# Expert-output scatters to DRAM: completion semaphores and the number in flight

A Trainium2 kernel in raw Bass, reviewed for correctness before it was run.

## The reference

~~~python
import numpy as np
import jax
import jax.numpy as jnp
def _softmax(x, axis=-1):
    return jax.nn.softmax(x, axis=axis)
def _gelu(x):
    return jax.nn.gelu(x, approximate=True)
def _silu(x):
    return jax.nn.silu(x)
def _sigmoid(x):
    return jax.nn.sigmoid(x)
def _layernorm(x, axis=-1, eps=1e-05):
    m = jnp.mean(x, axis=axis, keepdims=True)
    v = jnp.var(x, axis=axis, keepdims=True)
    return (x - m) / jnp.sqrt(v + eps)
def _scatter_add(tgt, idx, src, axis=0):
    return tgt.at[idx].add(src)
def _segment_sum(src, seg, n):
    return jax.ops.segment_sum(src, seg, n)
kernel_name = 'mk_xattn_ffn_d2_seqx_r8_188b6d'
def setup_inputs(seed: int=0):
    np.random.seed(seed)
    _w = jnp.asarray
    def _rec_inputs():
        import jax
        import jax.numpy as jnp
        _rk = jax.random.key(seed)
        x = -0.000125 + 0.9999 * jax.random.normal(jax.random.fold_in(_rk, 1), (4, 256, 256), jnp.float32)
        _lenS = 256 - jax.random.randint(jax.random.fold_in(_rk, 7), (4,), 0, max(1, 256 // 4) + 1, jnp.int32)
        _lenS2 = 256 - jax.random.randint(jax.random.fold_in(_rk, 8), (4,), 0, max(1, 256 // 4) + 1, jnp.int32)
        itok_BxS_13_99985 = jax.random.randint(jax.random.fold_in(_rk, 11), (4, 256), 13, 99986, jnp.int32)
        _ctx_2048P = jax.random.normal(jax.random.fold_in(_rk, 12), (4, 16, 256), jnp.float32)
        _ctx_2048c = jax.random.dirichlet(jax.random.fold_in(_rk, 512), 0.3 * jnp.ones((16,), jnp.float32), (4, 256))
        _ctx_2048t = jnp.einsum('bsk,bkd->bsd', _ctx_2048c, _ctx_2048P)
        _ctx_2048t = _ctx_2048t * jax.lax.rsqrt(jnp.mean(jnp.square(_ctx_2048t)) + 1e-12) * 0.953939
        ctx_2048 = 6.82029e-06 + 0.0200006 * (_ctx_2048t + 0.3 * jax.random.normal(jax.random.fold_in(_rk, 612), (4, 256, 256), jnp.float32))
        return (x, itok_BxS_13_99985, ctx_2048)
    x, itok_BxS_13_99985, ctx_2048 = _rec_inputs()
    def _L0_xattn_setup():
        import jax, jax.numpy as jnp
        import numpy as np
        B, S, D = (4, 512, 256)
        E = 4
        F = 1024 // E
        VOCAB = 12500
        key = jax.random.key(seed)
        k1, k2, k3, k4, k5 = jax.random.split(key, 5)
        hidden_states = jax.random.normal(k1, (B, S, D), dtype=jnp.float32)
        token_ids = jax.random.randint(k2, (B, S), 0, VOCAB, dtype=jnp.int64)
        Wg = jax.random.normal(k3, (E, F, D), dtype=jnp.float32) * 0.02
        Wu = jax.random.normal(k4, (E, F, D), dtype=jnp.float32) * 0.02
        Wd = jax.random.normal(k5, (E, D, F), dtype=jnp.float32) * 0.02
        return {'hidden_states': hidden_states, 'token_ids': token_ids, 'Wg': Wg, 'Wu': Wu, 'Wd': Wd}
    _L0_xattn_all = _L0_xattn_setup()
    _L0_xattn_in = {k: v for k, v in _L0_xattn_all.items() if k in ()}
    del _L0_xattn_all
    def _L0_ffn_setup():
        import jax, jax.numpy as jnp
        import numpy as np
        B, S, HID = (2, 256, 256)
        NUM_HEADS = 16
        HEAD_DIM = HID // NUM_HEADS
        NUM_EXPERTS = 8
        TOP_K = 2
        INTER = 512
        EPS = 1e-05
        def _rmsnorm(x, w, eps=EPS):
            return x * jax.lax.rsqrt(jnp.mean(x * x, axis=-1, keepdims=True) + eps) * w
        def _moe(x_flat, Wr, Wg, Wu, Wd):
            T = x_flat.shape[0]
            logits = x_flat @ Wr.T
            top_logits, top_idx = jax.lax.top_k(logits, TOP_K)
            probs = jax.nn.softmax(top_logits, axis=-1)
            cw = jnp.zeros((T, NUM_EXPERTS), x_flat.dtype)
            cw = cw.at[jnp.arange(T)[:, None], top_idx].add(probs)
            hg = jnp.einsum('eih,th->eti', Wg, x_flat)
            hu = jnp.einsum('eih,th->eti', Wu, x_flat)
            y = jnp.einsum('ehi,eti->eth', Wd, jax.nn.silu(hg) * hu)
            return jnp.einsum('eth,te->th', y, cw)
        key = jax.random.key(seed)
        ks = jax.random.split(key, 12)
        sd_h = 1.0 / np.sqrt(HID)
        sd_i = 1.0 / np.sqrt(INTER)
        return {'x': jax.random.normal(ks[0], (B, S, HID), jnp.float32), 'Wq': jax.random.normal(ks[1], (HID, HID), jnp.float32) * sd_h, 'Wk': jax.random.normal(ks[2], (HID, HID), jnp.float32) * sd_h, 'Wv': jax.random.normal(ks[3], (HID, HID), jnp.float32) * sd_h, 'Wo': jax.random.normal(ks[4], (HID, HID), jnp.float32) * sd_h, 'w_ln1': jnp.ones((HID,), jnp.float32), 'w_ln2': jnp.ones((HID,), jnp.float32), 'Wr': jax.random.normal(ks[5], (NUM_EXPERTS, HID), jnp.float32) * sd_h, 'Wg': jax.random.normal(ks[6], (NUM_EXPERTS, INTER, HID), jnp.float32) * sd_h, 'Wu': jax.random.normal(ks[7], (NUM_EXPERTS, INTER, HID), jnp.float32) * sd_h, 'Wd': jax.random.normal(ks[8], (NUM_EXPERTS, HID, INTER), jnp.float32) * sd_i}
    _L0_ffn_all = _L0_ffn_setup()
    _L0_ffn_in = {k: v for k, v in _L0_ffn_all.items() if k in ('Wq', 'Wk', 'Wv', 'Wo', 'w_ln1', 'w_ln2', 'Wr', 'Wg', 'Wu', 'Wd')}
    del _L0_ffn_all
    def _L1_xattn_setup():
        import jax, jax.numpy as jnp
        import numpy as np
        B_DIM, T_DIM, C_DIM = (16, 128, 256)
        def _wkv(w, u, k, v):
            Bn, Tn, Cn = k.shape
            NEG_INF = jnp.float32(-1e+38)
            def step(carry, kv_t):
                p, q, o = carry
                kt, vt = kv_t
                no = jnp.maximum(o, u + kt)
                A = jnp.exp(o - no)
                E = jnp.exp(u + kt - no)
                y = (A * p + E * vt) / (A * q + E)
                no2 = jnp.maximum(w + o, kt)
                A2 = jnp.exp(w + o - no2)
                E2 = jnp.exp(kt - no2)
                return ((A2 * p + E2 * vt, A2 * q + E2, no2), y)
            init = (jnp.zeros((Bn, Cn), k.dtype), jnp.zeros((Bn, Cn), k.dtype), jnp.full((Bn, Cn), NEG_INF, k.dtype))
            kT = jnp.moveaxis(k, 1, 0)
            vT = jnp.moveaxis(v, 1, 0)
            _, yT = jax.lax.scan(step, init, (kT, vT))
            return jnp.moveaxis(yT, 0, 1)
        key = jax.random.key(seed)
        k1, k2, k3, k4 = jax.random.split(key, 4)
        w = -jnp.exp(jax.random.normal(k1, (C_DIM,), jnp.float32))
        u = jax.random.normal(k2, (C_DIM,), jnp.float32)
        k = jax.random.normal(k3, (B_DIM, T_DIM, C_DIM), jnp.float32)
        v = jax.random.normal(k4, (B_DIM, T_DIM, C_DIM), jnp.float32)
        return {'B': B_DIM, 'T': T_DIM, 'C': C_DIM, 'w': w, 'u': u, 'k': k, 'v': v}
    _L1_xattn_all = _L1_xattn_setup()
    _L1_xattn_in = {k: v for k, v in _L1_xattn_all.items() if k in ('w', 'u')}
    del _L1_xattn_all
    def _L1_ffn_setup():
        import jax, jax.numpy as jnp
        import numpy as np
        EPS = 1e-05
        def activation_quant(x):
            scale = 127.0 / jnp.clip(jnp.max(jnp.abs(x), axis=-1, keepdims=True), EPS, None)
            return jnp.clip(jnp.round(x * scale), -128.0, 127.0) / scale
        def weight_quant(w):
            scale = 1.0 / jnp.clip(jnp.mean(jnp.abs(w)), EPS, None)
            return jnp.clip(jnp.round(w * scale), -1.0, 1.0) / scale
        def bitlinear(x, w):
            xq = x + jax.lax.stop_gradient(activation_quant(x) - x)
            wq = w + jax.lax.stop_gradient(weight_quant(w) - w)
            return jnp.einsum('bsd,hd->bsh', xq, wq)
        key = jax.random.key(seed)
        k1, k2, k3 = jax.random.split(key, 3)
        B, S, D, H = (4, 256, 256, 1024)
        x = jax.random.normal(k1, (B, S, D), dtype=jnp.float32)
        w1 = jax.random.normal(k2, (H, D), dtype=jnp.float32) * 0.02
        w2 = jax.random.normal(k3, (D, H), dtype=jnp.float32) * 0.02
        return {'x': x, 'w1': w1, 'w2': w2}
    _L1_ffn_all = _L1_ffn_setup()
    _L1_ffn_in = {k: v for k, v in _L1_ffn_all.items() if k in ('w1', 'w2')}
    del _L1_ffn_all
    return {'x': x, 'itok_BxS_13_99985': itok_BxS_13_99985, 'ctx_2048': ctx_2048, 'L0_ffn_Wq': _L0_ffn_in['Wq'], 'L0_ffn_Wk': _L0_ffn_in['Wk'], 'L0_ffn_Wv': _L0_ffn_in['Wv'], 'L0_ffn_Wo': _L0_ffn_in['Wo'], 'L0_ffn_w_ln1': _L0_ffn_in['w_ln1'], 'L0_ffn_w_ln2': _L0_ffn_in['w_ln2'], 'L0_ffn_Wr': _L0_ffn_in['Wr'], 'L0_ffn_Wg': _L0_ffn_in['Wg'], 'L0_ffn_Wu': _L0_ffn_in['Wu'], 'L0_ffn_Wd': _L0_ffn_in['Wd'], 'L1_xattn_w': _L1_xattn_in['w'], 'L1_xattn_u': _L1_xattn_in['u'], 'L1_ffn_w1': _L1_ffn_in['w1'], 'L1_ffn_w2': _L1_ffn_in['w2']}
def reference(x, itok_BxS_13_99985, ctx_2048, L0_ffn_Wq, L0_ffn_Wk, L0_ffn_Wv, L0_ffn_Wo, L0_ffn_w_ln1, L0_ffn_w_ln2, L0_ffn_Wr, L0_ffn_Wg, L0_ffn_Wu, L0_ffn_Wd, L1_xattn_w, L1_xattn_u, L1_ffn_w1, L1_ffn_w2):
    import jax
    import jax.numpy as jnp
    def _L0_xattn_ref(hidden_states, token_ids, Wg, Wu, Wd):
        import jax, jax.numpy as jnp
        import numpy as np
        B, S, D = (4, 512, 256)
        E = 4
        F = 1024 // E
        VOCAB = 12500
        tokens_per_expert = VOCAB // E
        tid = jnp.clip(token_ids, 0, VOCAB - 1)
        expert_ids = jnp.minimum(tid // tokens_per_expert, E - 1)
        out = jnp.zeros_like(hidden_states)
        for e in range(E):
            g = jax.nn.silu(jnp.einsum('bsd,fd->bsf', hidden_states, Wg[e]))
            u = jnp.einsum('bsd,fd->bsf', hidden_states, Wu[e])
            y = jnp.einsum('bsf,df->bsd', g * u, Wd[e])
            out = jnp.where((expert_ids == e)[..., None], y, out)
        return out
    def _L0_ffn_ref(x, Wq, Wk, Wv, Wo, w_ln1, w_ln2, Wr, Wg, Wu, Wd):
        import jax, jax.numpy as jnp
        import numpy as np
        B, S, HID = (2, 256, 256)
        NUM_HEADS = 16
        HEAD_DIM = HID // NUM_HEADS
        NUM_EXPERTS = 8
        TOP_K = 2
        INTER = 512
        EPS = 1e-05
        def _rmsnorm(x, w, eps=EPS):
            return x * jax.lax.rsqrt(jnp.mean(x * x, axis=-1, keepdims=True) + eps) * w
        def _moe(x_flat, Wr, Wg, Wu, Wd):
            T = x_flat.shape[0]
            logits = x_flat @ Wr.T
            top_logits, top_idx = jax.lax.top_k(logits, TOP_K)
            probs = jax.nn.softmax(top_logits, axis=-1)
            cw = jnp.zeros((T, NUM_EXPERTS), x_flat.dtype)
            cw = cw.at[jnp.arange(T)[:, None], top_idx].add(probs)
            hg = jnp.einsum('eih,th->eti', Wg, x_flat)
            hu = jnp.einsum('eih,th->eti', Wu, x_flat)
            y = jnp.einsum('ehi,eti->eth', Wd, jax.nn.silu(hg) * hu)
            return jnp.einsum('eth,te->th', y, cw)
        b, s, hid = x.shape
        residual = x
        xn = _rmsnorm(x, w_ln1)
        q = (xn @ Wq.T).reshape(b, s, NUM_HEADS, HEAD_DIM)
        k = (xn @ Wk.T).reshape(b, s, NUM_HEADS, HEAD_DIM)
        v = (xn @ Wv.T).reshape(b, s, NUM_HEADS, HEAD_DIM)
        scale = 1.0 / np.sqrt(HEAD_DIM)
        attn = jnp.einsum('bqhd,bkhd->bhqk', q, k) * scale
        causal = jnp.tril(jnp.ones((s, s), bool))
        attn = jnp.where(causal[None, None], attn, -jnp.inf)
        attn = jax.nn.softmax(attn, axis=-1)
        h = jnp.einsum('bhqk,bkhd->bqhd', attn, v).reshape(b, s, hid)
        x = residual + h @ Wo.T
        residual = x
        xn = _rmsnorm(x, w_ln2)
        moe_out = _moe(xn.reshape(-1, hid), Wr, Wg, Wu, Wd).reshape(b, s, hid)
        return residual + moe_out
    def _L1_xattn_ref(B, T, C, w, u, k, v):
        import jax, jax.numpy as jnp
        import numpy as np
        B_DIM, T_DIM, C_DIM = (16, 128, 256)
        def _wkv(w, u, k, v):
            Bn, Tn, Cn = k.shape
            NEG_INF = jnp.float32(-1e+38)
            def step(carry, kv_t):
                p, q, o = carry
                kt, vt = kv_t
                no = jnp.maximum(o, u + kt)
                A = jnp.exp(o - no)
                E = jnp.exp(u + kt - no)
                y = (A * p + E * vt) / (A * q + E)
                no2 = jnp.maximum(w + o, kt)
                A2 = jnp.exp(w + o - no2)
                E2 = jnp.exp(kt - no2)
                return ((A2 * p + E2 * vt, A2 * q + E2, no2), y)
            init = (jnp.zeros((Bn, Cn), k.dtype), jnp.zeros((Bn, Cn), k.dtype), jnp.full((Bn, Cn), NEG_INF, k.dtype))
            kT = jnp.moveaxis(k, 1, 0)
            vT = jnp.moveaxis(v, 1, 0)
            _, yT = jax.lax.scan(step, init, (kT, vT))
            return jnp.moveaxis(yT, 0, 1)
        return _wkv(w, u, k, v)
    def _L1_ffn_ref(x, w1, w2):
        import jax, jax.numpy as jnp
        import numpy as np
        EPS = 1e-05
        def activation_quant(x):
            scale = 127.0 / jnp.clip(jnp.max(jnp.abs(x), axis=-1, keepdims=True), EPS, None)
            return jnp.clip(jnp.round(x * scale), -128.0, 127.0) / scale
        def weight_quant(w):
            scale = 1.0 / jnp.clip(jnp.mean(jnp.abs(w)), EPS, None)
            return jnp.clip(jnp.round(w * scale), -1.0, 1.0) / scale
        def bitlinear(x, w):
            xq = x + jax.lax.stop_gradient(activation_quant(x) - x)
            wq = w + jax.lax.stop_gradient(weight_quant(w) - w)
            return jnp.einsum('bsd,hd->bsh', xq, wq)
        h = bitlinear(x, w1)
        h = jax.nn.gelu(h, approximate=False)
        return bitlinear(h, w2)
    x = x + _L0_xattn_ref(_layernorm(x, axis=-1), itok_BxS_13_99985, ctx_2048, ctx_2048, ctx_2048)
    x = x + _L0_ffn_ref(_layernorm(x, axis=-1), L0_ffn_Wq, L0_ffn_Wk, L0_ffn_Wv, L0_ffn_Wo, L0_ffn_w_ln1, L0_ffn_w_ln2, L0_ffn_Wr, L0_ffn_Wg, L0_ffn_Wu, L0_ffn_Wd)
    x = x + _L1_xattn_ref(4, 256, 256, L1_xattn_w, L1_xattn_u, _layernorm(x, axis=-1), ctx_2048)
    x = x + _L1_ffn_ref(_layernorm(x, axis=-1), L1_ffn_w1, L1_ffn_w2)
    return x
_drawn_inputs = setup_inputs
def setup_inputs(seed=0):
    import zlib
    import numpy as np
    out = dict(_drawn_inputs(seed))
    spreads = {'L0_ffn_w_ln1': (1.0, 0.2), 'L0_ffn_w_ln2': (1.0, 0.2)}
    factors = {}
    for name, (base, spread) in spreads.items():
        noise = np.random.default_rng([zlib.crc32(name.encode()), seed]).standard_normal(out[name].shape)
        drawn = base * np.exp(spread * noise) if base else spread * noise
        out[name] = jnp.asarray(drawn.astype(out[name].dtype))
    for name, factor in factors.items():
        out[name] = (out[name] * factor).astype(out[name].dtype)
    return out
~~~

## The kernel before

This version passed the check below.

Parts that the change does not touch are left out, as marked.

~~~python
import concourse.bass as bass
from concourse import mybir
from contextlib import ExitStack
def mixed_block_kernel(nc, x, ids, ctx_t, wqkv_t, wo_t, wr_t, wexp, ln1, ln2, ln2_col, decay, decay_row, bonus, w1_t, w2_t, out):
    F = mybir.dt.float32
    R = mybir.dt.float32r
    BF = mybir.dt.bfloat16
    I32 = mybir.dt.int32
    U32 = mybir.dt.uint32
    ALU = mybir.AluOpType
    ACT = mybir.ActivationFunctionType
    AX = mybir.AxisListType.X
    P = 128
    D = 256
    KC = D // P
    N = x.shape[0]
    NT = N // P
    B = 4
    S = N // B
    TB = S // P
    NE_A = ctx_t.shape[1]
    H = 16
    HD = D // H
    NE = wexp.shape[0]
    INTER = 512
    IC = INTER // P
    WE = wexp.shape[2]
    NSLOT = (2 * N + NE * (P - 1)) // P
    NSE = NSLOT + NSLOT % 2
    F1 = w1_t.shape[2]
    FC = F1 // P
    EPS = 1e-5
    MAGIC = 12582912.0
    BIG = 1e30
    ctx = ExitStack()
    with ctx:
        base = ctx.enter_context(ExitStack())
        def sb(scope, name, shape, dt=F):
            return scope.enter_context(nc.sbuf_tensor(name, shape, dt))
        def sem(name):
            return ctx.enter_context(nc.semaphore(name))
# ... lines 42 to 117 left out
        YB = 4
# ... lines 119 to 124 left out
        RING = 3
# ... lines 126 to 149 left out
        CLEAR = 832 - 4 * 3 * P
        E_RING = 8
# ... lines 152 to 176 left out
        slot_val = sb(scope_m, "slot_val", [P, 2, NT, 2, NSE], BF)
        xg = sb(scope_m, "xg", [P, NSLOT, D])
        xg_hi = sb(scope_m, "xg_hi", [P, 2, KC, P], R)
        xg_lo = sb(scope_m, "xg_lo", [P, 2, KC, P], R)
# ... lines 181 to 188 left out
        E_MAX = 1e18
        Q_FIRST = 1e-15
        H_AHEAD = 3
        H_BUF = 3
# ... lines 193 to 199 left out
        q_h = sb(scope_c, "q_h", [P, H_BUF, D])
        q_ht = sb(scope_c, "q_ht", [P, 2, KC, P], BF)
        q_g = sb(scope_c, "q_g", [P, 3, F1])
        q_gt = sb(scope_c, "q_gt", [P, 2, FC, P], BF)
        q_top = sb(scope_c, "q_top", [P, NT, 2])
        q_unit = sb(scope_c, "q_unit", [P, NT, 2])
        q_inv = sb(scope_c, "q_inv", [P, NT, 2])
        q_deq = sb(scope_c, "q_deq", [P, NT, 2])
        x_out = sb(scope_c, "x_out", [P, 2, D])
        scope_c.close()
        bank = [ctx.enter_context(nc.psum_tensor(f"bank{i}", [P, 512], F)) for i in range(8)]
        qk_dram = nc.dram_tensor("qk_dram", (B, 2, 2, P, KC * S), F, kind="Internal").ap()
        xn_dram = nc.dram_tensor("xn_dram", (N, D), F, kind="Internal").ap()
        y_dram = nc.dram_tensor("y_dram", (2 * N + NSE * P, D), F, kind="Internal").ap()
        in_x = [sem(f"in_x{i}") for i in range(3)]
        in_small = sem("in_small")
        in_ids = sem("in_ids")
        in_ctx = [sem(f"in_ctx{c}") for c in range(2)]
        in_attn_w = sem("in_attn_w")
        in_ffn_w = sem("in_ffn_w")
        in_expert = [sem(f"in_expert{i}") for i in range(RING)]
        split_u = sem("split_u")
        split_d = sem("split_d")
        in_rest = [sem(f"in_rest{i}") for i in range(RING)]
        consts = sem("consts")
        pool_chain = sem("pool_chain")
        dve_chain = sem("dve_chain")
        stats_in = [sem(f"stats_in{i}") for i in range(5)]
        rstd_in = [sem(f"rstd_in{i}") for i in range(5)]
        ctx_hi_in = sem("ctx_hi_in")
        ctx_lo_in = sem("ctx_lo_in")
        w_tot = sem("w_tot")
        wqkv_scaled = sem("wqkv_scaled")
        wr_scaled = sem("wr_scaled")
        a_h_in = sem("a_h_in")
        a_tr = sem("a_tr")
        a_hi_in = sem("a_hi_in")
        a_lo_in = sem("a_lo_in")
        a_up = sem("a_up")
        a_u_in = sem("a_u_in")
        a_sig_in = sem("a_sig_in")
        a_act_in = sem("a_act_in")
        a_tr2 = sem("a_tr2")
        a_hi2_in = sem("a_hi2_in")
        a_lo2_in = sem("a_lo2_in")
        a_down = sem("a_down")
        emask_in = sem("emask_in")
        a_u0 = sem("a_u0")
        a_y01 = sem("a_y01")
        a_y_in = sem("a_y_in")
        a_x = sem("a_x")
        b_xn = sem("b_xn")
        b_tr = sem("b_tr")
        b_ht = sem("b_ht")
        b_qk = sem("b_qk")
        b_hi = sem("b_hi")
        b_lo = sem("b_lo")
        parts_out = [sem(f"parts_out{b}") for b in range(B)]
        pack_in = [sem(f"pack_in{b}") for b in range(B)]
        pack_ones = sem("pack_ones")
        b_v = sem("b_v")
        b_vaug = sem("b_vaug")
        s_done = sem("s_done")
        max_done = sem("max_done")
        nm_tr = sem("nm_tr")
        nm_row = sem("nm_row")
        nm_in = [sem(f"nm_in{g}") for g in range(2 * B)]
        st_done = sem("st_done")
        exp_done = sem("exp_done")
        av_done = sem("av_done")
        o_copied = sem("o_copied")
        ep_ot = sem("ep_ot")
        ep_h = sem("ep_h")
        ep_ht = sem("ep_ht")
        ep_htc = sem("ep_htc")
        ep_wo = sem("ep_wo")
        ep_xn = sem("ep_xn")
        ep_lg = sem("ep_lg")
        ep_lgc = sem("ep_lgc")
        c_sum = sem("c_sum")
        c_x = sem("c_x")
        xn_out = [sem(f"xn_out{i}") for i in range(2)]
        gate_d = sem("gate_d")
        gate_e = sem("gate_e")
        route_in = sem("route_in")
        last_res = sem("last_res")
        route_mm = sem("route_mm")
        wo_mm = sem("wo_mm")
        wo_in = sem("wo_in")
        w_ready = sem("w_ready")
        GATHERS = 4
        IN_FLIGHT = 2
        xg_in = [sem(f"xg_in{i}") for i in range(GATHERS)]
        m_tr = sem("m_tr")
        m_xhi = sem("m_xhi")
        m_xlo = sem("m_xlo")
        m_g = sem("m_g")
        m_u = sem("m_u")
        m_sil = sem("m_sil")
        m_act = sem("m_act")
        m_at = sem("m_at")
        m_ahi = sem("m_ahi")
        m_alo = sem("m_alo")
        m_y = sem("m_y")
        m_yc = sem("m_yc")
        y_out = sem("y_out")
        yc_in = [sem(f"yc_in{i}") for i in range(YB)]
        c_h = sem("c_h")
        d_hn = sem("d_hn")
        c_tr = sem("c_tr")
        c_first = sem("c_first")
        wkv_row = sem("wkv_row")
        c_e = sem("c_e")
        c_f = sem("c_f")
        c_ev = sem("c_ev")
        c_pq = sem("c_pq")
        c_ytr = sem("c_ytr")
        c_ln = sem("c_ln")
        c_guess = sem("c_guess")
        d_inv_h = sem("d_inv_h")
        d_inv_g = sem("d_inv_g")
        d_deq_h = sem("d_deq_h")
        d_deq_g = sem("d_deq_g")
        d_hr = sem("d_hr")
        d_htr = sem("d_htr")
        d_htc = sem("d_htc")
        d_up = sem("d_up")
        d_gelu = sem("d_gelu")
        d_gr = sem("d_gr")
        d_gtr = sem("d_gtr")
        d_gtc = sem("d_gtc")
        d_down = sem("d_down")
        d_out = sem("d_out")
        out_done = [sem(f"out_done{i}") for i in range(2)]
        block = ctx.enter_context(nc.Block())
        NP = B * H // 2
        HP = H // 2
        HH = HP // 2
        MAX_ROW = 4 * HD - 1
        LEAD = 8
        FRONT = 6
        NM_AT = {max(2, HH * g - 3): g for g in range(1, 2 * B)}
        P_AT = {4: 6, 6: 7}
        W_LOAD_AT, W_ABS_AT, W_MEAN_AT, W_QUANT_AT = 1, 3, 8, 9
        W_UP = 2 * KC * INTER
        W_PIECES = 6
        GATHER_FIRST = NSLOT - W_PIECES
        EP_OT, EP_HT, EP_WO, EP_ADD, EP_RMS = 1, 2, 3, 4, 6
        V_AT = 6
        TWO_BANKS = V_AT + LEAD
        LAST_OUT = 3
        ROUTE_PICKED, ROUTE_ROW, ROUTE_VAL, ROUTE_TOK, ROUTE_POS = 1, 2, 4, 7, 8
        RANKED, SLOTTED = 1, 2
        WO_TURNED, WO_JOINED = 1, 2
        W_DIAG, W_SUMMED, W_SCALED, W_RESIDUAL, W_DONE = 1, 2, 3, 4, 5
        RESIDUAL_AT = {17: (0, 1), 18: (2, 3), 19: (4, 5), 20: (6, 7)}
        DIAG_AT = {0: range(0, 6), 1: range(6, 12), 2: range(12, 16)}
        EP_X, EP_Y, EP_Z = 0, 1, 7
        def rows_at(m):
            first, end = ((min(i + LEAD + 1, FRONT + 2 * (i + 1)) if i >= 0 else FRONT) for i in (max(m, 0) - 1, m))
            return range(first, min(end, NP))
        def row_banks(r):
            return bank[0:2] if r < TWO_BANKS and r % 2 == 0 else bank[2:4]
        def row_bank_free(r):
            return 2 * (r - 1) if r < TWO_BANKS else 2 * r
        def where(n):
            return n // H, n % H
        def ep_batch(m, at):
            b, hp = m // HP, m % HP
            return b - 1 if b >= 1 and hp == at else None
        def quad_at(m):
            g = m // 2 - 1
            return g if m % 2 == 0 and 0 <= g < NP // 2 else None
        KEY_BANK = [4, 5, 7, 3]
        SUM_BANK = [0, 1, 2, 3, 7, 0, 1, 3]
        AHEAD_H = 4
        EXP_BANK = [6, 2, 6, 2]
        def slot_onehot(engine, c):
            return engine.tensor_tensor(slot_oh[:, c, :, :], iota_p[:, :].unsqueeze(1).to_broadcast([P, NT, P]),
                                        pos_sf[:, 1, c, :].unsqueeze(2).to_broadcast([P, NT, P]), ALU.is_equal)
        def max_bank(g):
            return bank[5] if g == 0 else bank[EP_Z]
        def out_of(i):
            if i < NT - TB:
                return bank[(EP_X, EP_Y)[i % TB]][:, 0:D]
            return bank[(EP_X, LAST_OUT)[i % TB]][:, 0:D]
        def logits_of(i):
            if i < NT - TB:
                return bank[(EP_X, EP_Y)[i % TB]][:, D:D + NE]
            return bank[EP_Y][:, i % TB * NE:(i % TB + 1) * NE]
        def values_of(b):
            return ctx_sb[:, :, b * S:(b + 1) * S]
        def ctx_half(c):
            return slice(c * NE_A * D // 2, (c + 1) * NE_A * D // 2)
        wo_turned = qk_parts[:, 0, 0, :, :].rearrange("p k n -> p (k n)").bitcast(F)
        def sum_of(i):
            return bank[SUM_BANK[i]][:, 0:D]
        def keys_of(b):
            return bank[KEY_BANK[b]][:, :].rearrange("p (k t) -> p k t", k=KC)
        @block.sync
        def _(sp):
            xv = x.rearrange("(i p) d -> p i d", p=P)
            sp.dma_start(x_sb[:, 0:2, :], xv[:, 0:2, :]).then_inc(in_x[0], 16)
            for c in range(2):
                sp.dma_start(ctx_sb[:, :, ctx_half(c)], ctx_t.rearrange("(k p) e f -> p k (e f)", p=P)[:, :, ctx_half(c)])\
                    .then_inc(in_ctx[c], 16)
            sp.dma_start(ids_sb[:, :], ids).then_inc(in_ids, 16)
            for u, tiles in ((1, slice(2, 4)), (2, slice(4, NT))):
                sp.dma_start(x_sb[:, tiles, :], xv[:, tiles, :]).then_inc(in_x[u], 16)
            for dst, src in ((ln1_sb, ln1), (ln2_row, ln2.to_broadcast([P, D])), (ln2_sb, ln2_col), (decay_sb, decay), (w_row, decay_row), (bonus_sb, bonus)):
                sp.dma_start(dst[:, :], src).then_inc(in_small, 16)
            sp.dma_start(wqkv[:, :, 0:3 * D], wqkv_t.rearrange("(k p) n -> p k n", p=P)).then_inc(in_attn_w, 16)
            sp.dma_start(wo[:, :, 0:D], wo_t.rearrange("(k p) n -> p k n", p=P)).then_inc(in_attn_w, 16)
            sp.dma_start(wr, wr_t.rearrange("(k p) n -> p k n", p=P)).then_inc(in_attn_w, 16)
            def load_expert(e):
                r = e % RING
                sp.dma_start(we_lo[:, r * WE:r * WE + W_UP].bitcast(F), wexp[e][:, 0:W_UP]).then_inc(in_expert[r], 16)
                sp.dma_start(we_lo[:, r * WE + W_UP:(r + 1) * WE].bitcast(F), wexp[e][:, W_UP:WE])\
                    .then_inc(in_rest[r], 16)
            for e in range(RING - 1):
                load_expert(e)
            def load_pack(b):
                sp.wait_ge(parts_out[b], 32)
                if b == 3:
                    sp.wait_ge(st_done, H)
                else:
                    sp.wait_ge(pack_ones, 2 * (b + 1) if b < 2 else 8)
                for qk, pack, order in ((0, q_pack, (0, 1, 0)), (1, k_pack, (0, 0, 1))):
                    for odd in range(2):
                        for c, part in enumerate(order):
                            rows = slice(64 * odd + c, 64 * odd + 4 * HD, 4)
                            src = qk_dram[b, qk, part].rearrange("(o d c) (k n) -> o d (c k) n", o=2, d=HD, k=KC)[odd]
                            sp.dma_start(pack[b][rows, :, :].bitcast(F), src).then_inc(pack_in[b], 16)
            def store_parts(b):
                for qk in range(2):
                    sp.wait_ge(b_lo, 2 * b + qk + 1)
                    sp.dma_start(qk_dram[b, qk].rearrange("l p (k n) -> p l k n", k=KC),
                                 qk_parts[:, qk, :, :, :].bitcast(F)).then_inc(parts_out[b], 16)
            def store_max(g):
                sp.wait_ge(nm_row, g + 1)
                for odd in range(2):
                    r0 = 64 * odd + MAX_ROW
                    sp.dma_start(q_pack[g // 2][r0:r0 + 1, g % 2 * HH:(g % 2 + 1) * HH, :].bitcast(F),
                                 negmax_t[odd:H // 2:2, g % 2, :].bitcast(F)).then_inc(nm_in[g], 16)
            def store_x2(i):
                sp.wait_ge(ep_xn, i + 1)
                sp.dma_start(xn_dram[i * P:(i + 1) * P, :], x2_n[:, i % 2, :]).then_inc(xn_out[i % 2], 16)
            store_parts(0)
            load_pack(0)
            store_parts(1)
            load_pack(1)
            store_max(0)
            store_parts(2)
            store_max(1)
            load_pack(2)
            store_max(2)
            store_parts(3)
            store_max(3)
            load_pack(3)
            store_max(4)
            for i in range(TB):
                store_x2(i)
            sp.wait_ge(st_done, 2 * H)
            load_expert(RING - 1)
            store_max(5)
            for i in range(TB, 2 * TB):
                store_x2(i)
            store_max(6)
            store_max(7)
            for i in range(2 * TB, NT):
                store_x2(i)
            sp.wait_ge(b_v, B)
            sp.wait_ge(m_y, W_LOAD_AT + 1)
            sp.dma_start(w1_raw.rearrange("p (k n) -> p k n", k=KC), w1_t.rearrange("k p n -> p k n")).then_inc(in_ffn_w, 16)
            sp.wait_ge(parts_out[B - 1], 32)
            sp.dma_start(w2_raw.rearrange("p (k n) -> p k n", k=FC), w2_t.rearrange("k p n -> p k n")).then_inc(in_ffn_w, 16)
            sp.wait_ge(route_in, ROUTE_POS)
            for e in range(RING, NE):
                done = sp.value_load(incl_i[0:1, e - RING:e - RING + 1], min_val=0, max_val=NSLOT)
                sp.wait_ge(m_y, done + 1)
                load_expert(e)
            sp.wait_ge(w_ready, W_DONE)
            sp.wait_ge(y_out, 16 * NSLOT)
            for i in range(NT):
                if i >= YB:
                    sp.wait_ge(c_sum, i - YB + 1)
                src = y_dram[0:2 * N, :].rearrange("(c t p) d -> t p c d", c=2, p=P)[i]
                sp.dma_start(yc[:, i % YB, :, :], src).then_inc(yc_in[i % YB], 16)
            for i in range(NT):
                sp.wait_ge(d_out, i + 1)
                sp.dma_start(out[i * P:(i + 1) * P, :], x_out[:, i % 2, :]).then_inc(out_done[i % 2], 16)
            for u in range(2):
                sp.wait_ge(out_done[u], 16 * (NT // 2))
        @block.gpsimd
        def _(pool):
            g = nc.gpsimd
            chain = [0]
            def link(ins):
                chain[0] += 1
                ins.then_inc(pool_chain, 1)
                pool.wait_ge(pool_chain, chain[0])
            def rsqrt(kind, i):
                pool.wait_ge(stats_in[kind], i + 1)
                link(g.tensor_scalar(rs_tmp[:, kind, i, 0:1], mv[:, kind, i, 1:2], EPS, 1.0, ALU.add, ALU.mult))
                return g.tensor_tensor(rs[:, kind, i:i + 1], rs_tmp[:, kind, i, 0:1], neghalf[:, 0:1], ALU.pow)
            link(g.memset(neghalf[:, :], -0.5))
            link(g.memset(ident[:, :], 0.0))
            g.affine_select(out=ident[:, :], in_=ident[:, :], compare_op=ALU.not_equal, fill=1.0,
                            base=0, pattern=[[-1, P]], channel_multiplier=1).then_inc(consts, 1)
            for i in range(2):
                rsqrt(0, i).then_inc(rstd_in[0], 1)
            g.memset(ones_f[:, :], 1.0)
            g.memset(ones_b[:, :], 1.0)
            g.memset(earlier[:, :], 1.0)
            g.memset(ident_b[:, :], 0.0)
            g.memset(causal[:, :], 0.0)
            g.memset(causal_t[:, :], 0.0)
            g.memset(picked[:, :, :], 0.0)
            link(g.memset(zero8[:, :], 0.0))
            def pack_fill(b):
                g.memset(q_pack[b][:, :, :].bitcast(F), 0.0).then_inc(pack_ones, 1)
                g.memset(k_pack[b][:, :, :].bitcast(F), 1.0).then_inc(pack_ones, 1)
            pack_fill(0)
            for i in range(2, NT):
                rsqrt(0, i).then_inc(rstd_in[0], 1)
            g.affine_select(out=ident_b[:, :], in_=ident_b[:, :], compare_op=ALU.not_equal, fill=1.0,
                            base=0, pattern=[[-1, P]], channel_multiplier=1)
            g.affine_select(out=earlier[:, :], in_=earlier[:, :], compare_op=ALU.is_gt, fill=0.0,
                            base=0, pattern=[[1, P]], channel_multiplier=-1)
            for c in (0, 2):
                g.affine_select(out=causal_t[:, c * P:(c + 1) * P], in_=causal_t[:, c * P:(c + 1) * P],
                                compare_op=ALU.is_ge, fill=-BIG, base=0, pattern=[[1, P]], channel_multiplier=-1)
            link(g.affine_select(out=causal[:, P:2 * P], in_=causal[:, P:2 * P], compare_op=ALU.is_ge,
                                 fill=-BIG, base=0, pattern=[[-1, P]], channel_multiplier=1))
            pool.sem_inc(consts, 1)
            pool.wait_ge(in_attn_w, 48)
            pool.wait_ge(in_small, 96)
            for k in range(KC):
                last = g.tensor_scalar(wqkv[:, k, 0:3 * D], wqkv[:, k, 0:3 * D], ln1_sb[:, k:k + 1], 1.0, ALU.mult, ALU.mult)
            last.then_inc(wqkv_scaled, 1)
            for k in range(KC):
                last = g.tensor_scalar(wr[:, k, :], wr[:, k, :], ln2_sb[:, k:k + 1], 1.0, ALU.mult, ALU.mult)
            last.then_inc(wr_scaled, 1)
            pack_fill(1)
            for i in range(NT):
                pool.wait_ge(a_y_in, i + 1)
                link(g.tensor_tensor(x_sb[:, i, :], x_sb[:, i, :], a_y[:, i % 2, 0, :], ALU.add))
                g.tensor_tensor(x_sb[:, i, :], x_sb[:, i, :], a_y[:, i % 2, 1, :], ALU.add).then_inc(a_x, 1)
                if i == NT - 1:
                    pool.wait_ge(a_down, 2 * NT)
                    g.memset(v_aug[:, 0, :, :, :], 1.0).then_inc(pack_ones, 1)
                pool.wait_ge(stats_in[1], i + 1)
                g.tensor_scalar(rs_tmp[:, 1, i, 0:1], mv[:, 1, i, 1:2], EPS, 1.0, ALU.add, ALU.mult)
                link(g.tensor_scalar(rs_tmp[:, 1, i, 1:2], mv[:, 1, i, 1:2], 1.0 + EPS, EPS * EPS, ALU.mult, ALU.add))
                g.tensor_tensor(rs_b[:, i, :], rs_tmp[:, 1, i, 0:2], neghalf[:, :], ALU.pow).then_inc(rstd_in[1], 1)
            pool.wait_ge(b_xn, NT)
            g.memset(v_aug[:, 1, :, :, :], 1.0).then_inc(pack_ones, 1)
            pack_fill(2)
            g.memset(magic[:, 0:1], MAGIC)
            g.memset(magic[:, 1:2], MAGIC - 1.0)
            g.iota(iota_p[:, :], pattern=[[1, P]], base=0, channel_multiplier=0,
                   allow_small_or_imprecise_dtypes=True)
            g.iota(iota_e[:, :, :], pattern=[[0, NT], [1, NE]], base=0, channel_multiplier=0,
                   allow_small_or_imprecise_dtypes=True)
            g.iota(thresh[:, :, :], pattern=[[0, NE], [P, NT]], base=0, channel_multiplier=0,
                   allow_small_or_imprecise_dtypes=True)
            g.iota(iota_s[:, :, :], pattern=[[1, NSE], [0, NE]], base=0, channel_multiplier=0,
                   allow_small_or_imprecise_dtypes=True)
            g.iota(tok_no[:, :, :, 0], pattern=[[N, 2], [P, NT]], base=-2 * N, channel_multiplier=0,
                   allow_small_or_imprecise_dtypes=True)
            g.iota(tok_no[:, :, :, 1], pattern=[[0, 2], [0, NT]], base=0, channel_multiplier=1,
                   allow_small_or_imprecise_dtypes=True)
            g.iota(spare_row[:, :], pattern=[[P, NSE]], base=2 * N, channel_multiplier=1,
                   allow_small_or_imprecise_dtypes=True)
            link(g.iota(t_row[:, :, :], pattern=[[0, KC], [1, S]], base=0, channel_multiplier=0,
                        allow_small_or_imprecise_dtypes=True))
            g.affine_select(out=t_row[:, :, :], in_=t_row[:, :, :], compare_op=ALU.not_equal, fill=0.0,
                            base=-1, pattern=[[1, KC], [0, S]], channel_multiplier=1).then_inc(consts, 1)
            def split_piece(e, j):
                r = e % RING
                if j == 0:
                    pool.wait_ge(in_expert[r], 16 * (e // RING + 1))
                if j == 4:
                    pool.wait_ge(in_rest[r], 16 * (e // RING + 1))
                piece = slice(r * WE + j * WE // W_PIECES, r * WE + (j + 1) * WE // W_PIECES)
                link(g.tensor_scalar(we_hi[:, piece], we_lo[:, piece].bitcast(F), 1.0, 0.0, ALU.mult, ALU.add))
                last = g.tensor_tensor(we_lo[:, piece], we_lo[:, piece].bitcast(F), we_hi[:, piece].bitcast(F),
                                       ALU.subtract)
                if j == 3:
                    last.then_inc(split_u, 1)
                if j == 5:
                    last.then_inc(split_d, 1)
            def split_expert(e):
                for j in range(W_PIECES):
                    split_piece(e, j)
            split_expert(0)
            for m in range(NP + HP):
                bt = ep_batch(m, EP_WO)
                if bt is not None:
                    tiles = slice(bt * TB, (bt + 1) * TB)
                    pool.wait_ge(stats_in[2], TB * (bt + 1))
                    link(g.tensor_scalar(rs_tmp[:, 2, tiles, 1], rs_tmp[:, 2, tiles, 1], EPS, 1.0, ALU.add, ALU.mult))
                    g.tensor_tensor(rs[:, 2, tiles], rs_tmp[:, 2, tiles, 1], neghalf[:, :], ALU.pow).then_inc(rstd_in[2], 1)
                    if bt + 1 < RING:
                        split_expert(bt + 1)
            pool.wait_ge(route_in, ROUTE_TOK)
            for u in range(2):
                pool.wait_ge(xn_out[u], 16 * (NT // 2))
            pool.wait_ge(stats_in[2], NT)
            pool.wait_ge(last_res, TB)
            def gather(s):
                if s >= IN_FLIGHT:
                    landed = s - IN_FLIGHT
                    pool.wait_ge(xg_in[landed % GATHERS], 16 * (landed // GATHERS + 1))
                g.indirect_dma_start(xg[:, s, :], None, xn_dram,
                                     bass.IndirectOffsetOnAxis(slot_tok[:, s:s + 1], 0))\
                    .then_inc(xg_in[s % GATHERS], 16)
            for s in range(GATHER_FIRST):
                gather(s)
            s = GATHER_FIRST
            for e in range(RING, NE):
                for j in range(W_PIECES):
                    split_piece(e, j)
                    if j % 2 == 1 and s < NSLOT:
                        gather(s)
                        s += 1
            for s in range(NSLOT):
                pool.wait_ge(m_yc, s + 1)
                g.indirect_dma_start(y_dram, bass.IndirectOffsetOnAxis(y_row[:, s:s + 1], 0), xg[:, s, :], None)\
                    .then_inc(y_out, 16)
            def c_scale(i):
                last = rsqrt(3, i)
                link(last)
                last = g.tensor_scalar(rs_tmp[:, 3, i, 1:2], mv[:, 3, i, 0:1], rs[:, 3, i:i + 1], -1.0,
                                       ALU.mult, ALU.mult)
                last.then_inc(rstd_in[3], 1)
            def h_scale(i):
                link(rsqrt(4, i))
                g.tensor_scalar(rs_tmp[:, 4, i, 1:2], mv[:, 4, i, 0:1], rs[:, 4, i:i + 1], -1.0,
                                ALU.mult, ALU.mult).then_inc(rstd_in[4], 1)
            def c_times_v(b):
                pool.wait_ge(c_e, b + 1)
                e = e_now[:, b % 2, :, :]
                link(g.tensor_scalar(e, e, E_MAX, 0.0, ALU.min, ALU.max))
                if b >= 2:
                    pool.wait_ge(c_ytr, TB * (b - 1))
                g.tensor_tensor(e_v[:, b % 2, :, :], e, values_of(b), ALU.mult).then_inc(c_ev, 1)
            def d_round_h(i):
                pool.wait_ge(d_inv_h, i + 1)
                h = q_h[:, i % H_BUF, :]
                g.tensor_tensor(q_deq[:, i, 0:1], q_unit[:, i, 0:1], wmean[:, 0:1], ALU.mult).then_inc(d_deq_h, 1)
                g.tensor_scalar(h, h, q_inv[:, i, 0:1], MAGIC, ALU.mult, ALU.add).then_inc(d_hr, 1)
            def d_round_g(i):
                pool.wait_ge(d_inv_g, i + 1)
                g.tensor_scalar(q_g[:, i % 3, :], q_g[:, i % 3, :], q_inv[:, i, 1:2], MAGIC,
                                ALU.mult, ALU.add).then_inc(d_gr, 1)
                g.tensor_tensor(q_deq[:, i, 1:2], q_unit[:, i, 1:2], wmean[:, 1:2], ALU.mult).then_inc(d_deq_g, 1)
            for i in range(AHEAD_H):
                pool.wait_ge(stats_in[3], i + 1)
                g.tensor_tensor(rs[:, 3, i:i + 1], rs_tmp[:, 3, i, 0:1], neghalf[:, 0:1], ALU.pow).then_inc(rstd_in[3], 1)
            for i in range(AHEAD_H, NT):
                c_scale(i)
                if i == 4:
                    c_times_v(0)
                if i == 5:
                    c_times_v(1)
            c_times_v(2)
            for i in range(2):
                h_scale(i)
            c_times_v(3)
            for i in range(2, H_AHEAD):
                h_scale(i)
            for i in range(H_AHEAD, 5):
                rsqrt(4, i).then_inc(rstd_in[4], 1)
            for i in range(H_AHEAD):
                d_round_h(i)
                rsqrt(4, i + 5).then_inc(rstd_in[4], 1)
            for i in range(NT):
                d_round_g(i)
                if i + H_AHEAD < NT:
                    d_round_h(i + H_AHEAD)
        @block.scalar
        def _(act):
            a = nc.scalar
            a.preload_act_table(ACT.Silu)
            def ctx_high(c):
                act.wait_ge(in_ctx[c], 16)
                a.activation(ctx_hi[:, :, ctx_half(c)], ctx_sb[:, :, ctx_half(c)], ACT.Copy).then_inc(ctx_hi_in, 1)
            def a_first(i):
                act.wait_ge(a_tr, i + 1)
                if i >= 2:
                    act.wait_ge(a_up, 2 * (i - 1))
                a.activation(a_hi[:, i % 2, :, :].rearrange("p k n -> p (k n)"), bank[4][:, 0:D],
                             ACT.Copy).then_inc(a_hi_in, 1)
            def a_share(i):
                act.wait_ge(a_up, 2 * i + 1)
                if i >= 2:
                    act.wait_ge(a_act_in, i - 1)
                a.activation(a_u[:, i % 2, :], bank[0][:, 0:D], ACT.Copy, scale=emask[:, 0, i:i + 1]).then_inc(a_u0, 1)
            def a_shares2(i):
                act.wait_ge(a_down, 2 * i + 1)
                if i >= 2:
                    act.wait_ge(a_x, i - 1)
                for e in range(2):
                    last = a.activation(a_y[:, i % 2, e, :], bank[2][:, e * D:(e + 1) * D], ACT.Copy,
                                        scale=emask[:, e, i:i + 1])
                last.then_inc(a_y01, 1)
            def b_turned(i):
                act.wait_ge(b_tr, i + 1)
                a.activation(h_t[:, :, i * P:(i + 1) * P], bank[6][:, 0:D].rearrange("p (k n) -> p k n", k=KC),
                             ACT.Copy).then_inc(b_ht, 1)
            def b_high(m):
                b, qk = m // 2, m % 2
                act.wait_ge(b_qk, m + 1)
                if b >= 1:
                    act.wait_ge(parts_out[b - 1], 32)
                a.activation(qk_parts[:, qk, 0, :, :], bank[7][:, :].rearrange("p (k n) -> p k n", k=KC),
                             ACT.Copy, scale=(HD ** -0.5 if qk == 0 else 1.0)).then_inc(b_hi, 1)
            ctx_high(0)
            a_first(0)
            ctx_high(1)
            a_first(1)
            act.wait_ge(emask_in, 1)
            a_share(0)
            for i in range(NT):
                act.wait_ge(a_u_in, i + 1)
                a.activation(a_sig[:, i % 2, :], a_u[:, i % 2, :], ACT.Silu).then_inc(a_sig_in, 1)
                if i >= 4:
                    b_high(i - 4)
                act.wait_ge(a_tr2, i + 1)
                if i >= 2:
                    act.wait_ge(a_down, 2 * (i - 1))
                a.activation(a_acthi[:, i % 2, :, :].rearrange("p k n -> p (k n)"), bank[5][:, 0:D],
                             ACT.Copy).then_inc(a_hi2_in, 1)
                if i + 1 < NT:
# ... lines 735 to 817 left out
            m_silu(0)
            for s in range(NSLOT):
                if s + 1 < NSLOT:
                    m_silu(s + 1)
                m_ahigh(s)
                if s + 2 < NSLOT:
                    m_xhigh(s + 2)
                m_result(s)
# ... lines 826 to 918 left out
        def _(dve):
# ... lines 920 to 1010 left out
            W_HALF = KC * F1 // 2
# ... lines 1012 to 1242 left out
            m_gate(0)
            for s in range(NSLOT):
                m_alow(s)
                if s + 1 < NSLOT:
                    m_gate(s + 1)
                if s + 2 < NSLOT:
                    m_xlow(s + 2)
                for n in DIAG_AT.get(s, ()):
# ... lines 1251 to 1354 left out
        def _(pe):
# ... lines 1356 to 1532 left out
            def weighted_values(g):
# ... lines 1534 to 1542 left out
                for half in range(TB):
                    for n in range(4 * g, 4 * g + 4):
                        h = n % H
                        r = slice(32 * (n % 4), 32 * (n % 4) + 32)
                        E = E_sb[:, n % E_RING, :]
# ... lines 1548 to 1698 left out
            splits_next = splits_of(1)
            for s in range(NSLOT):
                if s + 1 < NSLOT:
                    pe.wait_ge(split_u, splits_next)
                    pe.wait_ge(m_xlo, s + 2)
# ... lines 1704 to 1706 left out
                transpose_d(bank[5], act_m[:, s % 2, :], chunks=IC).then_inc(m_at, 1)
                if s + 1 < NSLOT:
                    m_up(s + 1, 1, r_next)
                if s == W_MEAN_AT:
# ... lines 1711 to 1716 left out
                if s == W_MEAN_AT + 1:
                    pe.wait_ge(w_ready, W_SCALED)
                if s + 2 < NSLOT:
                    m_transpose(s + 2)
                    r_after = place_of(s + 2)
                    splits_after = splits_of(s + 2)
                m_down(s, r_now)
                if s + 2 < NSLOT:
                    r_now, r_next = r_next, r_after
                    splits, splits_next = splits_next, splits_after
                else:
                    r_now, splits = r_next, splits_next
            pe.wait_ge(m_yc, NSLOT)
            pe.wait_ge(wkv_row, 1)
            pe.wait_ge(consts, 3)
# ... lines 1732 to 1844 left out
def kernel(**inputs):
# ... lines 1846 to 1850 left out
    P, D = 128, 256
    x = arr("x")
    wg, wu, wd = arr("L0_ffn_Wg"), arr("L0_ffn_Wu"), arr("L0_ffn_Wd")
    NE, INTER = wg.shape[0], wg.shape[1]
# ... lines 1855 to 1883 left out
    for name, a in laid.items():
        a = np.ascontiguousarray(a)
        arrays[f"in_{name}"] = a
        args.append(nc.dram_tensor(f"in_{name}", a.shape, mybir.dt.from_np(a.dtype), kind="ExternalInput").ap())
    out = nc.dram_tensor("out", (x.shape[0] * x.shape[1], D), mybir.dt.float32, kind="ExternalOutput").ap()
# ... lines 1889 to 1892 left out
~~~

## The change

The scatters that send each expert slot's result from `xg` to `y_dram` used one shared completion semaphore and were all allowed to be in flight together. This version splits `y_out` into two semaphores chosen by slot parity. The Pool queue now waits for the scatter two slots earlier before it issues the next one, so at most two are outstanding and each semaphore counts one transfer at a time. The sync queue waits for both totals before it reads the results back.

~~~diff
--- before.py
+++ after.py
@@ -301,9 +301,9 @@
         m_ahi = sem("m_ahi")
         m_alo = sem("m_alo")
         m_y = sem("m_y")
         m_yc = sem("m_yc")
-        y_out = sem("y_out")
+        y_out = [sem(f"y_out{i}") for i in range(2)]
         yc_in = [sem(f"yc_in{i}") for i in range(YB)]
         c_h = sem("c_h")
         d_hn = sem("d_hn")
         c_tr = sem("c_tr")
@@ -478,9 +478,10 @@
                 done = sp.value_load(incl_i[0:1, e - RING:e - RING + 1], min_val=0, max_val=NSLOT)
                 sp.wait_ge(m_y, done + 1)
                 load_expert(e)
             sp.wait_ge(w_ready, W_DONE)
-            sp.wait_ge(y_out, 16 * NSLOT)
+            for u in range(2):
+                sp.wait_ge(y_out[u], 16 * ((NSLOT + 1 - u) // 2))
             for i in range(NT):
                 if i >= YB:
                     sp.wait_ge(c_sum, i - YB + 1)
                 src = y_dram[0:2 * N, :].rearrange("(c t p) d -> t p c d", c=2, p=P)[i]
@@ -624,10 +625,12 @@
                         gather(s)
                         s += 1
             for s in range(NSLOT):
                 pool.wait_ge(m_yc, s + 1)
+                if s >= 2:
+                    pool.wait_ge(y_out[s % 2], 16 * (s // 2))
                 g.indirect_dma_start(y_dram, bass.IndirectOffsetOnAxis(y_row[:, s:s + 1], 0), xg[:, s, :], None)\
-                    .then_inc(y_out, 16)
+                    .then_inc(y_out[s % 2], 16)
             def c_scale(i):
                 last = rsqrt(3, i)
                 link(last)
                 last = g.tensor_scalar(rs_tmp[:, 3, i, 1:2], mv[:, 3, i, 0:1], rs[:, 3, i:i + 1], -1.0,
~~~

## The check

The check is the build for the chip, then a run in the instruction-level simulator with its race detector on. The run must end, and the outputs must be finite and agree with the reference within bounds. The ways it can end:

A. it passes
B. a data race: two accesses to the same memory (SBUF, PSUM or DRAM) that nothing orders, a PSUM bank conflict among them
C. a semaphore race: a wait that different increments can meet, or an increment or clear that is not ordered with a wait and can change what the wait sees
D. deadlock or hang: instructions wait on each other for ever, whether the build finds the cycle, the simulator stops, or the run times out
E. NaN or inf turns up in an output or on the way
F. wrong values: finite, but they differ from the reference by more than the check allows
G. a read of memory that was never written or still holds another tile's data, or an access out of bounds
H. the build refuses the kernel: no space, an operand or instruction that the hardware rules do not allow, or a check of the builder such as low-precision accumulation
I. the chip stops the program with an error

## The review, before the run

**Trip counts.** With N = 1024, NE = 8 and P = 128, `NSLOT = (2 * N + NE * (P - 1)) // P` is 3064 // 128 = 23. The even slots 0, 2, …, 22 are twelve and the odd slots 1, …, 21 are eleven. Each scatter adds 16 through `.then_inc(y_out[s % 2], 16)`, so the final values are 192 and 176.

**Sync's final wait.** `16 * ((NSLOT + 1 - u) // 2)` gives 16 * (24 // 2) = 192 for u = 0 and 16 * (23 // 2) = 176 for u = 1. Both are exact: not too low, so no scatter is missed, and not too high, so sync cannot hang. Both waits stand before the first `yc` load, so every write to `y_dram` has landed before it is read.

**Pool's new wait.** `if s >= 2: pool.wait_ge(y_out[s % 2], 16 * (s // 2))`.
- s = 2 waits for 16 on semaphore 0, which only slot 0 has raised.
- s = 3 waits for 16 on semaphore 1, raised only by slot 1.
- s = 21 waits for 160 on semaphore 1, where slots 1, 3, …, 19 are ten transfers.
- s = 22 waits for 176 on semaphore 0, where slots 0, 2, …, 20 are eleven.

At each wait the target equals everything issued so far on that semaphore. Partial completions of a later transfer therefore cannot meet it. The Trainium skill page "DMA: Bandwidth & Descriptors" warns of exactly this when two transfers in flight share a counter. Here each semaphore has one transfer outstanding at a time, so no semaphore race arises.

**Deadlock.** A scatter that has been issued needs nothing further from Pool or any other engine to finish. Its source is ready by `pool.wait_ge(m_yc, s + 1)`, which comes before the issue. Pool does no other work between scatters, and its next work follows the loop. The wait therefore closes no cycle. The existing `gather` uses the same pattern with `xg_in` and `IN_FLIGHT = 2`.

**Data races.**
- Scatter s reads `xg[:, s, :]`, ordered after its final write by `m_yc`. That is unchanged.
- Scatters write rows of `y_dram` chosen by `y_row`. Unused rows go to `spare_row`, which is distinct per slot and partition. The earlier version let all 23 run unordered and passed, and the new waits only add order.
- The `yc` loads follow both `y_out` waits in sync's program order. Anything that relies on `yc_in` to know that `xg` has been read still gets that through sync.
- After the loop slots 21 and 22 may still be in flight while Pool enters the next phase. Before, even more could be.

**Build.** `y_out` is now a list. Every shown use indexes it: sync's wait, Pool's wait and Pool's increment. A bare `y_out` in an omitted section would fail at build. The natural consumers, Pool as producer and sync as reader, are both visible and converted. The names `y_out0` and `y_out1` do not collide with any shown semaphore. The shown declarations come to about 155 semaphores after the addition, against the 256 on the core, of which some are reserved. Reusing `u` as a loop variable in sync is harmless, since its earlier loops have finished.

**Numerics, shapes, reads.** No operand, index, dtype or address changes. The results reach `y_dram` exactly as before, and uninitialised reads are no more likely than in the passing version.

**Least trusted place.** It is the arithmetic of the two totals for odd NSLOT, together with the possibility of an unconverted use of `y_out` in the hidden code. The arithmetic closes at 12 and 11. The hidden use is improbable.

Chances: A 95%, B 1%, C 1%, D 1%, E 0.2%, F 0.4%, G 0.4%, H 1%, I 0%.

Forecast: A

## The result

The version passed the check.

## An earlier try

An earlier version of this change failed with a semaphore race:

~~~text
SemaphoreRace: Pool (I-741) waits for semaphore $221 y_out >= 16, which can be met by Pool (I-733) (incremented it to 16) and also by Pool (I-737) (incremented it to 32): on hardware the wait may pass after either.
~~~

From that version to this one:

~~~diff
--- before.py
+++ after.py
@@ -296,19 +296,19 @@
         m_g = sem("m_g")
         m_u = sem("m_u")
         m_sil = sem("m_sil")
         m_act = sem("m_act")
         m_at = sem("m_at")
         m_ahi = sem("m_ahi")
         m_alo = sem("m_alo")
         m_y = sem("m_y")
         m_yc = sem("m_yc")
-        y_out = sem("y_out")
+        y_out = [sem(f"y_out{i}") for i in range(2)]
         yc_in = [sem(f"yc_in{i}") for i in range(YB)]
         c_h = sem("c_h")
         d_hn = sem("d_hn")
         c_tr = sem("c_tr")
         c_first = sem("c_first")
         wkv_row = sem("wkv_row")
         c_e = sem("c_e")
         c_f = sem("c_f")
         c_ev = sem("c_ev")
@@ -473,19 +473,20 @@
             sp.dma_start(w1_raw.rearrange("p (k n) -> p k n", k=KC), w1_t.rearrange("k p n -> p k n")).then_inc(in_ffn_w, 16)
             sp.wait_ge(parts_out[B - 1], 32)
             sp.dma_start(w2_raw.rearrange("p (k n) -> p k n", k=FC), w2_t.rearrange("k p n -> p k n")).then_inc(in_ffn_w, 16)
             sp.wait_ge(route_in, ROUTE_POS)
             for e in range(RING, NE):
                 done = sp.value_load(incl_i[0:1, e - RING:e - RING + 1], min_val=0, max_val=NSLOT)
                 sp.wait_ge(m_y, done + 1)
                 load_expert(e)
             sp.wait_ge(w_ready, W_DONE)
-            sp.wait_ge(y_out, 16 * NSLOT)
+            for u in range(2):
+                sp.wait_ge(y_out[u], 16 * ((NSLOT + 1 - u) // 2))
             for i in range(NT):
                 if i >= YB:
                     sp.wait_ge(c_sum, i - YB + 1)
                 src = y_dram[0:2 * N, :].rearrange("(c t p) d -> t p c d", c=2, p=P)[i]
                 sp.dma_start(yc[:, i % YB, :, :], src).then_inc(yc_in[i % YB], 16)
             for i in range(NT):
                 sp.wait_ge(d_out, i + 1)
                 sp.dma_start(out[i * P:(i + 1) * P, :], x_out[:, i % 2, :]).then_inc(out_done[i % 2], 16)
             for u in range(2):
@@ -619,22 +620,22 @@
             s = GATHER_FIRST
             for e in range(RING, NE):
                 for j in range(W_PIECES):
                     split_piece(e, j)
                     if j % 2 == 1 and s < NSLOT:
                         gather(s)
                         s += 1
             for s in range(NSLOT):
                 pool.wait_ge(m_yc, s + 1)
-                if s >= IN_FLIGHT:
-                    pool.wait_ge(y_out, 16 * (s - IN_FLIGHT + 1))
+                if s >= 2:
+                    pool.wait_ge(y_out[s % 2], 16 * (s // 2))
                 g.indirect_dma_start(y_dram, bass.IndirectOffsetOnAxis(y_row[:, s:s + 1], 0), xg[:, s, :], None)\
-                    .then_inc(y_out, 16)
+                    .then_inc(y_out[s % 2], 16)
             def c_scale(i):
                 last = rsqrt(3, i)
                 link(last)
                 last = g.tensor_scalar(rs_tmp[:, 3, i, 1:2], mv[:, 3, i, 0:1], rs[:, 3, i:i + 1], -1.0,
                                        ALU.mult, ALU.mult)
                 last.then_inc(rstd_in[3], 1)
             def h_scale(i):
                 link(rsqrt(4, i))
                 g.tensor_scalar(rs_tmp[:, 4, i, 1:2], mv[:, 4, i, 0:1], rs[:, 4, i:i + 1], -1.0,
~~~

## Why

Three places carry the risk: the new Pool wait, sync's two totals, and the data around the scatters.

**The Pool wait.** N = 1024, NE = 8 and P = 128 give NSLOT = 3064 // 128 = 23. The line `pool.wait_ge(y_out[s % 2], 16 * (s // 2))` asks for s // 2 whole transfers, and exactly that many have been issued on that semaphore before trip s. At s = 2 only slot 0 has raised `y_out[0]`. At s = 22 the eleven even slots 0 to 20 have been issued on it, and the target is 176.

Each semaphore therefore has at most one transfer outstanding at the wait, and no other transfer can bring it to the target.

The earlier try decides that this is the point that matters. It had one `y_out` and waited for `16 * (s - IN_FLIGHT + 1)` from `s >= IN_FLIGHT`. With `IN_FLIGHT = 2`, trip s = 2 waits for 16 while slots 0 and 1 may both be running.

The message names that wait: `y_out >= 16` can be met by the increment to 16 and by the one to 32. Those are the scatters of slots 0 and 1. Nothing orders their completions, so the count of 16 did not identify slot 0. Splitting the semaphore by parity removes the second candidate.

The version before the change also had one semaphore and up to 23 scatters in flight, and it passed. Its only shown wait was `sp.wait_ge(y_out, 16 * NSLOT)`, which nothing short of all the transfers can meet. A shared counter was sound for the total and unsound for an intermediate value.

**Sync's totals.** `16 * ((NSLOT + 1 - u) // 2)` gives 192 and 176, for twelve even and eleven odd slots. Slot 22 is issued only after slot 20 has landed, and slot 21 only after slot 19, so each last value also has one source. Together the two waits mean what the old one meant: all 23 scatters have landed before the first `yc` load.

**Progress.** In Pool's code the scatter of slot s - 2 stands two trips before the wait that names it. That scatter had its source through `m_yc` before it was issued, so it needs no later Pool instruction to finish.

**Data.** `xg[:, s, :]` is still guarded by `pool.wait_ge(m_yc, s + 1)`, and no address changes. The passing version before had weaker ordering between the scatters, and the new waits only add to it.

**Slips that would break it, none of them run.**
- `16 * (s // 2 + 1)` would make trip 2 wait for 32 on `y_out[0]`. Only slot 2 itself could bring that, and its issue stands after the wait, so Pool would stop.
- `16 * (s // 2 - 1)` would make trip 4 wait for 16 with slot 2 possibly in flight. That is the earlier try's ambiguity again.
- `16 * (NSLOT // 2)` for both totals would release sync at 176 on `y_out[0]` with slot 22 unfinished, and the `yc` loads could race with its write.
- Twelve transfers for both would ask for 192 on `y_out[1]`, which ends at 176, and sync would hang.

**Not settled.** The runs do not show whether the scatters need a limit at all, since the unlimited version passed too. They give no timing either.

## On a chip

The simulator pass does not show whether a limit of two scatters in flight matters to the descriptor space of the Pool queue, or what it costs in time; no chip run is shown. The page "Debugging Trainium Hangs" lists too many descriptors for the SBUF carveout on the Pool queue as a cause of hangs, but nothing shown counts this kernel's descriptors against that space.

## The review in hindsight

The forecast was right. The deciding step was "At each wait the target equals everything issued so far on that semaphore", worked at s = 2, 3, 21 and 22. The earlier try's message confirms that this was the right property to test: its one-semaphore form fails at the first such wait, s = 2, where 32 had been issued against a target of 16.

The two totals, 192 and 176, were worked out correctly for an odd NSLOT. The worry about an unconverted `y_out` was reasonable and is closed by the pass, since the kernel built and ran.

One phrase is loose. The review says `gather` "uses the same pattern"; in fact it rotates over `GATHERS = 4` semaphores with `IN_FLIGHT = 2`. What the two share is that a semaphore never has two transfers outstanding, so the conclusion stands.

## What to carry to other kernels

When a wait for an intermediate count is added to a stream of DMAs, compare its target with everything that any engine may have issued on that semaphore by the time the wait passes. If that is more than the target names, and nothing orders the transfers' completions, a later transfer can help meet the wait, which is the semaphore race the simulator reported for the earlier try; a wait for the full total does not have this trouble. Give each transfer in flight its own semaphore, as the page "DMA: Bandwidth & Descriptors" advises, and then recompute every final total for an odd number of trips.
